# A change to a kernel

A Trainium2 kernel in Tile for eight cores. Each change is traced through the code before it is run; then its result is given, and at the end why.

## The inputs

From the reference program:

~~~python
kernel_name = 'mk_seq_preln_d1_jaxref_r8_c82277'
_drawn_inputs = setup_float32
def setup_float32(seed: int=0):
    np.random.seed(seed)
    _w = jnp.asarray
    def _L0_attn_setup():
        import jax, jax.numpy as jnp
        import numpy as np
        D_ATT_IN = 128
        NUM_HEADS = 16
        D_Q = 64
        D_V = 64
        D_MODEL = 128
        def _trunc_normal(key, shape, std):
            return jax.random.truncated_normal(key, -3.0, 3.0, shape, dtype=jnp.float32) * std
        key = jax.random.key(0)
        k_x, k_q, k_k, k_v, k_o = jax.random.split(key, 5)
        def init_w(k, out_f, in_f):
            s = np.sqrt(2.0 / (in_f + out_f))
            return _trunc_normal(k, (out_f, in_f), s)
        return {'in_features': jax.random.normal(k_x, (4, 256, D_ATT_IN), dtype=jnp.float32), 'w_q': init_w(k_q, NUM_HEADS * D_Q, D_ATT_IN), 'w_k': init_w(k_k, NUM_HEADS * D_Q, D_ATT_IN), 'w_v': init_w(k_v, NUM_HEADS * D_V, D_ATT_IN), 'w_o': init_w(k_o, D_MODEL, NUM_HEADS * D_V)}
    _L0_attn_in = _L0_attn_setup()
    def _L0_ffn_setup():
        import jax, jax.numpy as jnp
        import numpy as np
        E, K, D, H = (8, 2, 128, 256)
        B, S = (1, 128)
        def _grouped_swiglu(x_sorted, counts, w1, w2, w3):
            if hasattr(jax.lax, 'ragged_dot'):
                gs = counts.astype(jnp.int32)
                h = jax.nn.silu(jax.lax.ragged_dot(x_sorted, w1, gs)) * jax.lax.ragged_dot(x_sorted, w3, gs)
                return jax.lax.ragged_dot(h, w2, gs)
            pos = jnp.arange(x_sorted.shape[0])
            eid = jnp.searchsorted(jnp.cumsum(counts), pos, side='right')
            out = jnp.zeros((x_sorted.shape[0], w2.shape[-1]), x_sorted.dtype)
            for e in range(w1.shape[0]):
                xm = jnp.where((eid == e)[:, None], x_sorted, 0.0)
                he = jax.nn.silu(xm @ w1[e]) * (xm @ w3[e])
                out = out + he @ w2[e]
            return out
        key = jax.random.key(0)
        k0, k1, k2, k3, k4 = jax.random.split(key, 5)
        sD = 1.0 / np.sqrt(D)
        sH = 1.0 / np.sqrt(H)
        return {'hidden_states': jax.random.normal(k0, (B, S, D), jnp.float32), 'gate_w': jax.random.normal(k1, (E, D), jnp.float32) * sD, 'w1': jax.random.normal(k2, (E, D, H), jnp.float32) * sD, 'w2': jax.random.normal(k3, (E, H, D), jnp.float32) * sH, 'w3': jax.random.normal(k4, (E, D, H), jnp.float32) * sD}
    _L0_ffn_in = _L0_ffn_setup()
    _d = {'L0_attn_in_features': _L0_attn_in['in_features'], 'L0_attn_w_q': _L0_attn_in['w_q'], 'L0_attn_w_k': _L0_attn_in['w_k'], 'L0_attn_w_v': _L0_attn_in['w_v'], 'L0_attn_w_o': _L0_attn_in['w_o'], 'L0_ffn_gate_w': _L0_ffn_in['gate_w'], 'L0_ffn_w1': _L0_ffn_in['w1'], 'L0_ffn_w2': _L0_ffn_in['w2'], 'L0_ffn_w3': _L0_ffn_in['w3']}
    _x0 = _d['L0_attn_in_features']
    _d['L0_attn_in_features'] = jax.random.normal(jax.random.fold_in(jax.random.key(0), 1), (4, 1024, 128), dtype=_x0.dtype)
    del _x0
    return _d
def setup_float32(seed=0):
    import zlib
    import numpy as np
    out = dict(_drawn_inputs(seed))
    spreads = {}
    factors = {}
    for name, (base, spread) in spreads.items():
        noise = np.random.default_rng([zlib.crc32(name.encode()), seed]).standard_normal(out[name].shape)
        drawn = base * np.exp(spread * noise) if base else spread * noise
        out[name] = jnp.asarray(drawn.astype(out[name].dtype))
    for name, factor in factors.items():
        out[name] = (out[name] * factor).astype(out[name].dtype)
    return out
def setup_inputs():
    return {k: jnp.asarray(v).astype(jnp.bfloat16) for k, v in setup_float32(0).items()}
~~~

## The kernel

This version passes the check below.

~~~python
from contextlib import ExitStack
import concourse.bass as bass
from concourse import mybir
F32 = mybir.dt.float32
BF16 = mybir.dt.bfloat16
AF = mybir.ActivationFunctionType
OP = mybir.AluOpType
AX = mybir.AxisListType
ET = mybir.EngineType
NEG = -1e30
def input_shard_spec():
    return {"L0_attn_in_features": (("core_a", "core_b"), None, None)}
def kernel(tc, ins, outs):
    nc = tc.nc
    x = ins["L0_attn_in_features"]
    wq, wk, wv, wo = (ins["L0_attn_w_" + c] for c in "qkvo")
    gw, w1, w2, w3 = (ins["L0_ffn_" + c] for c in ("gate_w", "w1", "w2", "w3"))
    out = outs[0]
    act = nc.scalar.activation
    mm = nc.tensor.matmul
    vec, pool = nc.vector, nc.gpsimd
    with ExitStack() as es:
        cp = es.enter_context(tc.sbuf_pool(name="const", bufs=1))
        wp = es.enter_context(tc.sbuf_pool(name="work", bufs=10))
        psM = es.enter_context(tc.psum_pool(name="psM", bufs=1))
        psO = es.enter_context(tc.psum_pool(name="psO", bufs=2))
        psE = es.enter_context(tc.psum_pool(name="psE", bufs=3))
        psS = es.enter_context(tc.psum_pool(name="psS", bufs=2))
        xall = cp.tile([128, 4, 2, 128], BF16, name="xall")
        xr = x[0].rearrange("(t p r) d -> p t r d", t=4, r=2)
        wqs = cp.tile([128, 8, 128], BF16, name="wqs")
        wks = cp.tile([128, 8, 128], BF16, name="wks")
        wvs = cp.tile([128, 8, 128], BF16, name="wvs")
        wos = cp.tile([128, 128, 8], BF16, name="wos")
        gws = cp.tile([128, 128], BF16, name="gws")
        w1s = cp.tile([128, 8, 128, 2], BF16, name="w1s")
        w3s = cp.tile([128, 8, 128, 2], BF16, name="w3s")
        w2s = cp.tile([128, 8, 2, 128], BF16, name="w2s")
        xq = cp.tile([128, 4, 128], BF16, name="xq")
        xn = cp.tile([128, 8, 128], BF16, name="xn")
        xnT = cp.tile([128, 8, 128], BF16, name="xnT")
        A = cp.tile([128, 128], BF16, name="A")
        B = cp.tile([128, 128], BF16, name="B")
        woT = cp.tile([128, 8, 128], BF16, name="woT")
        gwT = cp.tile([128, 8], BF16, name="gwT")
        QT = cp.tile([128, 4, 128], BF16, name="QT")
        V = cp.tile([128, 8, 132], BF16, name="V")
        eps = cp.tile([128, 1], F32, name="eps")
        mhalf = cp.tile([128, 2], F32, name="mhalf")
        zero = cp.tile([128, 512], BF16, name="zero")
        ident = cp.tile([128, 128], BF16, name="ident")
        maskS = cp.tile([128, 2, 128], BF16, name="maskS")
        maskT = cp.tile([128, 2, 128], BF16, name="maskT")
        x1 = cp.tile([128, 4, 128], F32, name="x1")
        xn2 = cp.tile([128, 4, 128], BF16, name="xn2")
        xn2T = cp.tile([128, 4, 128], BF16, name="xn2T")
        wr = cp.tile([128, 4, 8], BF16, name="wr")
        rsm = cp.tile([128, 4], F32, name="rsm")
        every = cp.tile([128, 4, 8, 128], BF16, name="every")
        def bank(pl, tag, shape, dt=F32):
            return pl.tile(shape, dt, name=tag)
        def dummy(n, ap):
            for _ in range(n):
                mm(ap, zero[:, 0:128], zero[:], start=True, stop=True, skip_group_check=True)
        nc.scalar.preload_act_table_set("natural_log_exp_and_others")
        nc.sync.dma_start(out=xall[:, 0:2], in_=xr[:, 0:2])
        nc.scalar.dma_start(out=xall[:, 2:4], in_=xr[:, 2:4])
        nc.sync.dma_start(out=wks[:], in_=wk.rearrange("(p c) i -> p c i", c=8))
        nc.scalar.dma_start(out=wqs[:], in_=wq.rearrange("(p c) i -> p c i", c=8))
        nc.sync.dma_start(out=wos[:], in_=wo.rearrange("m (p c) -> m p c", c=8))
        nc.sync.dma_start(out=wvs[:], in_=wv.rearrange("(p c) i -> p c i", c=8))
        vec.memset(zero[:], 0.0)
        vec.memset(eps[:], 1e-5)
        vec.memset(V[:, :, 128:129], 1.0)
        vec.memset(gws[:], 0.0)
        nc.sync.dma_start(out=gws[0:8, :], in_=gw[:, :])
        nc.sync.dma_start(out=w1s[:], in_=w1.rearrange("e d (p c) -> d e p c", c=2))
        nc.sync.dma_start(out=w3s[:], in_=w3.rearrange("e d (p c) -> d e p c", c=2))
        nc.sync.dma_start(out=w2s[:], in_=w2.rearrange("e (p c) d -> p e c d", c=2))
        group = [list(range(8))]
        cc = es.enter_context(tc.collective(replica_groups=group, shared_outs=[every[:]], sems=4))
        xblk = [xall[:, j // 2, j % 2] for j in range(8)]
        with tc.manual_schedule(engines={ET.PE, ET.Activation, ET.DVE, ET.Pool}):
            h_ac = nc.scalar.snap(nc.scalar.partition_id() % 2, min_val=0, max_val=1)
            pool.memset(ident[:], 0.0)
            pool.affine_select(
                out=ident[:], in_=ident[:], compare_op=OP.not_equal, fill=1.0, base=0, pattern=[[-1, 128]], channel_multiplier=1
            )
            h_pl = pool.snap(pool.partition_id() % 2, min_val=0, max_val=1)
            mwS = cp.tile([128, 129], BF16, name="mwS")
            mwT = cp.tile([128, 129], BF16, name="mwT")
            pool.memset(mwS[:], 0.0)
            pool.affine_select(
                out=mwS[:], in_=mwS[:], compare_op=OP.is_ge, fill=NEG, base=0, pattern=[[-1, 129]], channel_multiplier=1
            )
            pool.memset(mwT[:], 0.0)
            pool.affine_select(
                out=mwT[:], in_=mwT[:], compare_op=OP.is_ge, fill=NEG, base=-1, pattern=[[1, 129]], channel_multiplier=-1
            )
            pool.tensor_copy(maskS[:, 0], mwS[:, 0:128])
            pool.tensor_copy(maskS[:, 1], mwS[:, bass.ds(1 - h_pl, 128)])
            pool.tensor_copy(maskT[:, 0], mwT[:, 1:129])
            pool.tensor_copy(maskT[:, 1], mwT[:, bass.ds(h_pl, 128)])
            pool.memset(mhalf[:], -0.5)
            st1 = cp.tile([128, 8, 6], F32, name="st1")
            mv1 = cp.tile([128, 8, 2], F32, name="mv1")
            ls1 = cp.tile([128, 8], F32, name="ls1")
            rs1 = cp.tile([128, 8], F32, name="rs1")
            def stats(js):
                for j in js:
                    vec.bn_stats(out=st1[:, j], in_=xblk[j])
            def aggr(js):
                for j in js:
                    vec.bn_aggr(out=mv1[:, j], in_=st1[:, j])
            def rstd(hf):
                c = slice(4 * hf, 4 * hf + 4)
                act(ls1[:, c], mv1[:, c, 1], AF.Ln, bias=eps[:])
                act(rs1[:, c], ls1[:, c], AF.Exp, scale=-0.5)
            nm1 = cp.tile([128, 8], F32, name="nm1")
            def shift(hf):
                c = slice(4 * hf, 4 * hf + 4)
                vec.scalar_tensor_tensor(nm1[:, c], mv1[:, c, 0], -1.0, rs1[:, c], OP.mult, OP.mult)
            def norm(e, js):
                for j in js:
                    e.tensor_scalar(xn[:, j], xblk[j], rs1[:, j : j + 1], nm1[:, j : j + 1], OP.mult, OP.add)
            a_ps = bank(psO, "o", [128, 128])
            wt0 = bank(psO, "o", [128, 512])
            dummy(9, wt0[:])
            stats(range(0, 4))
            aggr(range(0, 4))
            rstd(0)
            stats(range(4, 7))
            shift(0)
            norm(pool, (3,))
            norm(vec, (0, 1))
            act(xn[:, 2], xblk[2], AF.Identity, scale=rs1[:, 2:3], bias=nm1[:, 2:3])
            stats((7,))
            aggr(range(4, 8))
            for c in range(8):
                mm(a_ps[:], wqs[:, c], wks[:, c], start=c == 0, stop=c == 7)
            act(A[:], a_ps[:], AF.Copy, scale=1.0 / 32.0)
            t0 = bank(psM, "m", [128, 4, 128], BF16)
            for j in (0, 1, 2, 3):
                nc.tensor.transpose(t0[:, j], xn[:, j], ident[:])
            vec.tensor_copy(xnT[:, 0:4], t0[:])
            rstd(1)
            q0 = bank(psE, "e", [128, 2, 2, 128])
            mm(q0[:].rearrange("d t r q -> d (t r q)"), A[:], xnT[:, 0:4], start=True, stop=True)
            def q_copy(hf, q):
                nc.scalar.copy(
                    QT[:, 2 * hf : 2 * hf + 2], q[:, :, bass.ds(h_ac, 1), :].rearrange("d t a q -> d t (a q)")
                )
            q_copy(0, q0)
            shift(1)
            norm(pool, (7,))
            norm(vec, (4, 5, 6))
            pool.tensor_copy(xq[:], xall[:, :, bass.ds(h_pl, 1), :].rearrange("p t a d -> p t (a d)"))
            def scores(t, b):
                nk = 2 * t + 2
                n = min(4, nk - b)
                last = b + n == nk
                s = bank(psS, "s", [128, 4, 128])
                mm(s[:, 0:n], QT[:, t], xnT[:, b : b + n], start=True, stop=not last)
                if last:
                    mm(s[:, n - 2 : n], ident[:], maskS[:], start=False, stop=True)
                return s
            mx = cp.tile([128, 4, 4], F32, name="mx")
            ngm = cp.tile([128, 4], BF16, name="ngm")
            def rowmax(t, b, s, j0=0, n=None):
                n = n or min(4, 2 * t + 2 - b)
                i = b // 4 if n == 4 or t == 2 else (b + j0) // 2
                dst = mx[:, t, i : i + 1] if t >= 2 else ngm[:, t : t + 1]
                vec.tensor_reduce(dst, s[:, j0 : j0 + n].rearrange("q j k -> q (j k)"), AX.X, OP.max, negate=True)
            def rowmin(t, n):
                vec.tensor_reduce(ngm[:, t : t + 1], mx[:, t, 0:n], AX.X, OP.min)
            def scores_t(t, b):
                nk = 2 * t + 2
                n = min(4, nk - b)
                st = bank(psE, "e", [128, 4, 128])
                for j in range(n):
                    mm(st[:, j], xnT[:, b + j], QT[:, t], start=j == 0, stop=False, skip_group_check=True)
                if b + n == nk:
                    mm(st[:, n - 2 : n], ident[:], maskT[:], start=False, stop=False, skip_group_check=True)
                return st
            def sub_max(t, b, st):
                n = min(4, 2 * t + 2 - b)
                mm(
                    st[:, 0:n],
                    ngm[:, t : t + 1].to_broadcast([128, 128]),
                    ident[:].unsqueeze(1).to_broadcast([128, n, 128]),
                    start=False,
                    stop=True,
                    skip_group_check=True,
                )
            pts = [cp.tile([128, 2 * t + 2, 128], BF16, name="pt%d" % t) for t in range(4)]
            def probs(t, b, st):
                n = min(4, 2 * t + 2 - b)
                act(pts[t][:, b : b + n], st[:, 0:n], AF.Exp)
            def attend(t):
                nk = 2 * t + 2
                o = bank(psO, "o", [128, 129])
                for j in range(nk):
                    mm(o[:], pts[t][:, j], V[:, j, 0:129], start=j == 0, stop=j == nk - 1)
                return o
            rds = [cp.tile([128, 1], F32, name="rd%d" % t) for t in range(4)]
            def denom(t, o):
                vec.reciprocal(rds[t][:], o[:, 128:129])
            def residual(t, o):
                vec.scalar_tensor_tensor(x1[:, t], o[:, 0:128], rds[t][:], xq[:, t], OP.mult, OP.add)
            def values(j0):
                v = bank(psM, "m", [128, 4, 128])
                for j in range(4):
                    mm(v[:, j], xnT[:, j0 + j], B[:], start=j == 0, stop=j == 3, skip_group_check=True)
                nc.scalar.copy(V[:, j0 : j0 + 4, 0:128], v[:])
            wa_ps = bank(psM, "m", [128, 4, 128], BF16)
            for c in range(4):
                nc.tensor.transpose(wa_ps[:, c], wos[:, :, c], ident[:])
            wb_ps = bank(psO, "o", [128, 4, 128], BF16)
            for c in range(4):
                nc.tensor.transpose(wb_ps[:, c], wos[:, :, 4 + c], ident[:])
            s0 = scores(0, 0)
            vec.tensor_copy(woT[:, 0:4], wa_ps[:])
            nc.scalar.copy(woT[:, 4:8], wb_ps[:])
            t1 = bank(psO, "o", [128, 4, 128], BF16)
            for j in range(4):
                nc.tensor.transpose(t1[:, j], xn[:, 4 + j], ident[:])
            s1 = scores(1, 0)
            rowmax(0, 0, s0)
            vec.tensor_copy(xnT[:, 4:8], t1[:])
            rowmax(1, 0, s1)
            b_ps = bank(psO, "o", [128, 128])
            for c in range(8):
                mm(b_ps[:], wvs[:, c], woT[:, c], start=c == 0, stop=c == 7)
            nc.scalar.copy(B[:], b_ps[:])
            q1 = bank(psE, "e", [128, 2, 2, 128])
            mm(q1[:].rearrange("d t r q -> d (t r q)"), A[:], xnT[:, 4:8], start=True, stop=True)
            q_copy(1, q1)
            st0 = scores_t(0, 0)
            sub_max(0, 0, st0)
            probs(0, 0, st0)
            g_ps = bank(psO, "o", [128, 128], BF16)
            nc.tensor.transpose(g_ps[:], gws[:], ident[:])
            vec.tensor_copy(gwT[:], g_ps[:, 0:8])
            s2a = scores(2, 0)
            rowmax(2, 0, s2a)
            values(0)
            s2b = scores(2, 4)
            rowmax(2, 4, s2b)
            st1_ = scores_t(1, 0)
            sub_max(1, 0, st1_)
            probs(1, 0, st1_)
            s3a = scores(3, 0)
            o0 = attend(0)
            rowmin(2, 2)
            denom(0, o0)
            rowmax(3, 0, s3a, 0, 2)
            residual(0, o0)
            st2a = scores_t(2, 0)
            sub_max(2, 0, st2a)
            st2b = scores_t(2, 4)
            sub_max(2, 4, st2b)
            probs(2, 0, st2a)
            probs(2, 4, st2b)
            s3b = scores(3, 4)
            st2 = cp.tile([128, 4, 6], F32, name="st2")
            mv2 = cp.tile([128, 4, 2], F32, name="mv2")
            rs2 = cp.tile([128, 4], F32, name="rs2")
            def ln2_stat(t):
                vec.bn_stats(out=st2[:, t], in_=x1[:, t])
            def ln2_aggr(t):
                vec.bn_aggr(out=mv2[:, t], in_=st2[:, t])
            def ln2_rstd(t0, n):
                c = slice(t0, t0 + n)
                if t0 == 0:
                    act(rs2[:, c], mv2[:, c, 1], AF.Ln, bias=eps[:])
                    act(rs2[:, c], rs2[:, c], AF.Exp, scale=-0.5)
                else:
                    pool.tensor_scalar(rs2[:, c], mv2[:, c, 1], 1e-5, None, OP.add)
                    pool.tensor_tensor(rs2[:, c], rs2[:, c], mhalf[:, 0:n], OP.pow)
            def ln2_apply(t0, n):
                for t in range(t0, t0 + n):
                    vec.tensor_scalar(xn2[:, t], x1[:, t], mv2[:, t, 0:1], rs2[:, t : t + 1], OP.subtract, OP.mult)
            def ln2_turn(t0, n, copy):
                tt = bank(psM, "m", [128, n, 128], BF16)
                for u in range(n):
                    nc.tensor.transpose(tt[:, u], xn2[:, t0 + u], ident[:])
                copy(xn2T[:, t0 : t0 + n], tt[:])
            def logits(t0, n):
                l = bank(psM, "m", [128, n, 8])
                for u in range(n):
                    mm(l[:, u], xn2T[:, t0 + u], gwT[:], start=u == 0, stop=u == n - 1, skip_group_check=True)
                return l
            top = cp.tile([128, 4, 8], F32, name="top")
            df = cp.tile([128, 4, 8], F32, name="df")
            sl = cp.tile([128, 4, 8], F32, name="sl")
            th = cp.tile([128, 4, 8], F32, name="th")
            dn = cp.tile([128, 4, 8], F32, name="dn")
            ex = cp.tile([128, 4, 8], F32, name="ex")
            def route_max(t0, n, l):
                for u in range(n):
                    vec.max(out=top[:, t0 + u], in_=l[:, u])
            def route_cmp(t0, n, l):
                c = slice(t0, t0 + n)
                vec.tensor_tensor(df[:, c], l[:], top[:, c, 0:1].to_broadcast([128, n, 8]), OP.subtract)
                vec.tensor_tensor(sl[:, c], l[:], top[:, c, 1:2].to_broadcast([128, n, 8]), OP.is_ge)
            def route_a(t0, n, l):
                route_max(t0, n, l)
                route_cmp(t0, n, l)
            def route_exp(t0, n):
                c = slice(t0, t0 + n)
                if t0 == 0:
                    act(ex[:, c], df[:, c], AF.Exp)
                else:
                    act(th[:, c], df[:, c], AF.Tanh, scale=0.5)
                    act(dn[:, c], th[:, c], AF.Copy, scale=-1.0, bias=1.0)
            def route_b(t0, n):
                c = slice(t0, t0 + n)
                if t0 == 0:
                    vec.tensor_tensor(wr[:, c], ex[:, c], sl[:, c], OP.mult)
                    return
                vec.reciprocal(dn[:, c], dn[:, c])
                pool.tensor_scalar(th[:, c], th[:, c], 1.0, None, OP.add)
                pool.tensor_tensor(ex[:, c], th[:, c], dn[:, c], OP.mult)
                pool.tensor_tensor(wr[:, c], ex[:, c], sl[:, c], OP.mult)
            def route_sum(hf):
                c = slice(2 * hf, 2 * hf + 2)
                vec.tensor_reduce(rsm[:, c], ex[:, c], AX.X, OP.add)
                vec.reciprocal(rsm[:, c], rsm[:, c])
            dg = [cp.tile([128, 8, 128], BF16, name="dg%d" % t) for t in range(4)]
            xw = [cp.tile([128, 8, 128], BF16, name="xw%d" % t) for t in range(4)]
            def diag(t, e0, e1, e):
                n = e1 - e0
                e.tensor_tensor(
                    dg[t][:, e0:e1],
                    ident[:].unsqueeze(1).to_broadcast([128, n, 128]),
                    wr[:, t, e0:e1].unsqueeze(2).to_broadcast([128, n, 128]),
                    OP.mult,
                )
            def weigh(t, e0, e1, copy, pre=0, where=(psE, "e")):
                ps = bank(*where, [128, 4, 128])
                dummy(pre, ps[:].rearrange("p e q -> p (e q)"))
                n = e1 - e0
                mm(ps[:, 0:n], xn2[:, t], dg[t][:, e0:e1], start=True, stop=True)
                copy(xw[t][:, e0:e1], ps[:, 0:n])
            rowmax(3, 0, s3a, 2, 2)
            ln2_stat(0)
            rowmax(3, 4, s3b, 0, 2)
            ln2_aggr(0)
            ln2_rstd(0, 1)
            rowmax(3, 4, s3b, 2, 2)
            rowmin(3, 4)
            o1 = attend(1)
            denom(1, o1)
            ln2_apply(0, 1)
            values(4)
            st3a = scores_t(3, 0)
            st3b = scores_t(3, 4)
            sub_max(3, 0, st3a)
            sub_max(3, 4, st3b)
            probs(3, 0, st3a)
            probs(3, 4, st3b)
            residual(1, o1)
            ln2_turn(0, 1, vec.tensor_copy)
            ln2_stat(1)
            o2 = attend(2)
            l0 = logits(0, 1)
            route_max(0, 1, l0)
            denom(2, o2)
            route_cmp(0, 1, l0)
            route_exp(0, 1)
            nc.scalar.preload_act_table_set("silu_and_others")
            ln2_aggr(1)
            ln2_rstd(1, 1)
            residual(2, o2)
            route_b(0, 1)
            o3 = attend(3)
            denom(3, o3)
            def up(t, k, ws, rhs, pl, tag):
                h = bank(pl, tag, [128, 2, 2, 128])
                for e in range(2):
                    for c in range(2):
                        mm(
                            h[:, e, c],
                            ws[:, 2 * k + e, :, c],
                            rhs(2 * k + e),
                            start=e == 0 and c == 0,
                            stop=e == 1 and c == 1,
                            skip_group_check=True,
                        )
                return h
            def up1(t, k):
                h = up(t, k, w1s, lambda e: xn2T[:, t], psE, "e")
                s = wp.tile([128, 2, 2, 128], BF16, name="s")
                act(s[:], h[:], AF.Silu)
                return s
            def up3(t, k):
                return up(t, k, w3s, lambda e: xw[t][:, e], psS, "s")
            def gate(h, s):
                g = wp.tile([128, 2, 2, 128], BF16, name="g")
                vec.tensor_tensor(g[:], h[:], s[:], OP.mult)
                return g
            def down(y, k, g):
                for e in range(2):
                    for c in range(2):
                        mm(
                            y[:],
                            g[:, e, c],
                            w2s[:, 2 * k + e, c],
                            start=k == 0 and e == 0 and c == 0,
                            stop=k == 3 and e == 1 and c == 1,
                        )
            outv = out.rearrange("b (t p hh) d -> t p b (hh d)", t=4, hh=2)
            def finish(t, y):
                mine = cp.tile([128, 128], BF16, name="mine%d" % t)
                if t == 2:
                    yw = cp.tile([128, 128], F32, name="yw")
                    act(yw[:], y[:], AF.Copy, scale=rsm[:, t : t + 1])
                    pool.tensor_tensor(mine[:], yw[:], x1[:, t], OP.add)
                else:
                    vec.scalar_tensor_tensor(mine[:], y[:], rsm[:, t : t + 1], x1[:, t], OP.mult, OP.add)
                inc = cc.remote_dma_broadcast_einops(
                    every[:, t], mine[:], remote_sem=cc.sems[t], repeat="R p f -> S p R f"
                )
                cc.wait_inc(cc.sems[t], inc, acquire=[every[:, t]])
                nc.sync.dma_start(out=outv[t], in_=every[:, t].rearrange("p (b hh) d -> p b (hh d)", hh=2))
            state = {}
            def route2():
                route_a(2, 2, logits(2, 2))
                route_exp(2, 2)
            def route2b():
                route_b(2, 2)
                diag(2, 0, 4, pool)
                diag(2, 4, 8, pool)
                diag(3, 0, 4, pool)
                diag(3, 4, 8, pool)
            def spread(t, e0, where):
                ps = bank(*where, [128, 2, 128])
                for i in range(2):
                    e = e0 + i
                    mm(
                        ps[:, i],
                        wr[:, t, e : e + 1].to_broadcast([128, 128]),
                        ident[:],
                        start=i == 0,
                        stop=i == 1,
                        skip_group_check=True,
                    )
                vec.tensor_tensor(
                    xw[t][:, e0 : e0 + 2], ps[:], xn2T[:, t].unsqueeze(1).to_broadcast([128, 2, 128]), OP.mult
                )
            steps = [(t, k) for t in range(4) for k in range(4)]
            ss, gs, ys = {}, {}, {}
            sc = nc.scalar.copy
            M = (psM, "m")
            ss[0] = up1(*steps[0])
            spread(0, 0, (psS, "s"))
            diag(0, 4, 8, pool)
            residual(3, o3)
            ss[1] = up1(*steps[1])
            spread(0, 2, (psS, "s"))
            ln2_apply(1, 1)
            ln2_stat(2)
            ss[2] = up1(*steps[2])
            def first():
                ln2_stat(3)
                ln2_aggr(2)
                ln2_aggr(3)
                ln2_rstd(2, 2)
            def second():
                ln2_turn(1, 1, sc)
            def third():
                l1 = logits(1, 1)
                route_a(1, 1, l1)
                route_exp(1, 1)
            def fourth():
                ln2_apply(2, 2)
            def fifth():
                route_b(1, 1)
                diag(1, 0, 4, pool)
                diag(1, 4, 8, pool)
            between = {0: [second], 1: [third], 2: [fifth], 3: [fourth]}
            lead = {0: 4, 1: 5, 2: 7, 3: 8}
            hooks = {
                0: [first],
                1: [lambda: weigh(0, 4, 8, sc, where=M)],
                3: [lambda: ln2_turn(2, 2, sc), lambda: weigh(1, 0, 4, sc, where=M)],
                4: [lambda: weigh(1, 4, 8, sc, where=M)],
                5: [lambda: route_sum(0)],
                7: [lambda: weigh(2, 0, 4, sc, where=M)],
                8: [lambda: weigh(2, 4, 8, sc, where=M), lambda: route_sum(1)],
                10: [lambda: weigh(3, 0, 4, sc, where=M)],
                11: [lambda: weigh(3, 4, 8, sc, where=M)],
            }
            post = {3: [route2], 4: [route2b]}
            nxt = 3
            for i in range(len(steps) + 2):
                if i < len(steps):
                    t, k = steps[i]
                    h = up3(t, k)
                    for f in between.get(i, ()):
                        f()
                    gs[i] = gate(h, ss.pop(i))
                for f in hooks.get(i, ()):
                    f()
                while nxt < min(len(steps), lead.get(i, i + 5)):
                    ss[nxt] = up1(*steps[nxt])
                    nxt += 1
                if i >= 2:
                    t, k = steps[i - 2]
                    if k == 0:
                        ys[t] = bank(psO, "o", [128, 128])
                    down(ys[t], k, gs.pop(i - 2))
                    if k == 3:
                        finish(t, ys[t])
                for f in post.get(i, ()):
                    f()
~~~

## The check

Each version is built for the chip and then run in the instruction-level simulator with its race detector on. The run must end, and the outputs must be finite and agree with the reference within bounds. A version can fail by a data race, a semaphore race, a deadlock, NaN or inf, wrong values, a read of memory that it has not written, or a refusal by the build. The simulator fills memory that was never written with NaN and refuses most reads of bytes that still belong to an earlier tile. Tile gives a tile its slot at its first write; tiles of one tag take their slots in the order in which the code first writes them, while other ready work may be reordered; a deadlock over slots is found when the kernel is built.

## Change 1, to the kernel above

~~~diff
--- before.py
+++ after.py
@@ -22,9 +22,9 @@
     with ExitStack() as es:
         cp = es.enter_context(tc.sbuf_pool(name="const", bufs=1))
         wp = es.enter_context(tc.sbuf_pool(name="work", bufs=10))
-        psM = es.enter_context(tc.psum_pool(name="psM", bufs=1))
+        psM = es.enter_context(tc.psum_pool(name="psM", bufs=2))
         psO = es.enter_context(tc.psum_pool(name="psO", bufs=2))
-        psE = es.enter_context(tc.psum_pool(name="psE", bufs=3))
+        psE = es.enter_context(tc.psum_pool(name="psE", bufs=2))
         psS = es.enter_context(tc.psum_pool(name="psS", bufs=2))
         xall = cp.tile([128, 4, 2, 128], BF16, name="xall")
         xr = x[0].rearrange("(t p r) d -> p t r d", t=4, r=2)
@@ -320,8 +320,11 @@
                     return
                 vec.reciprocal(dn[:, c], dn[:, c])
                 pool.tensor_scalar(th[:, c], th[:, c], 1.0, None, OP.add)
+                pool.tensor_tensor(sl[:, c], th[:, c], sl[:, c], OP.mult)
+                pool.tensor_tensor(wr[:, c], sl[:, c], dn[:, c], OP.mult)
+            def route_ex(t0, n):
+                c = slice(t0, t0 + n)
                 pool.tensor_tensor(ex[:, c], th[:, c], dn[:, c], OP.mult)
-                pool.tensor_tensor(wr[:, c], ex[:, c], sl[:, c], OP.mult)
             def route_sum(hf):
                 c = slice(2 * hf, 2 * hf + 2)
                 vec.tensor_reduce(rsm[:, c], ex[:, c], AX.X, OP.add)
@@ -424,15 +427,6 @@
                 cc.wait_inc(cc.sems[t], inc, acquire=[every[:, t]])
                 nc.sync.dma_start(out=outv[t], in_=every[:, t].rearrange("p (b hh) d -> p b (hh d)", hh=2))
             state = {}
-            def route2():
-                route_a(2, 2, logits(2, 2))
-                route_exp(2, 2)
-            def route2b():
-                route_b(2, 2)
-                diag(2, 0, 4, pool)
-                diag(2, 4, 8, pool)
-                diag(3, 0, 4, pool)
-                diag(3, 4, 8, pool)
             def spread(t, e0, where):
                 ps = bank(*where, [128, 2, 128])
                 for i in range(2):
@@ -452,47 +446,61 @@
             ss, gs, ys = {}, {}, {}
             sc = nc.scalar.copy
             M = (psM, "m")
+            S = (psS, "s")
             ss[0] = up1(*steps[0])
-            spread(0, 0, (psS, "s"))
+            spread(0, 0, S)
             diag(0, 4, 8, pool)
-            residual(3, o3)
             ss[1] = up1(*steps[1])
-            spread(0, 2, (psS, "s"))
+            spread(0, 2, S)
             ln2_apply(1, 1)
-            ln2_stat(2)
-            ss[2] = up1(*steps[2])
-            def first():
+            def route1():
+                weigh(0, 4, 8, sc, where=M)
+                l1 = logits(1, 1)
+                route_max(1, 1, l1)
+                ln2_stat(2)
+                route_cmp(1, 1, l1)
+                route_exp(1, 1)
+            def route1b():
+                route_b(1, 1)
                 ln2_stat(3)
                 ln2_aggr(2)
                 ln2_aggr(3)
                 ln2_rstd(2, 2)
-            def second():
-                ln2_turn(1, 1, sc)
-            def third():
-                l1 = logits(1, 1)
-                route_a(1, 1, l1)
-                route_exp(1, 1)
-            def fourth():
-                ln2_apply(2, 2)
-            def fifth():
-                route_b(1, 1)
-                diag(1, 0, 4, pool)
                 diag(1, 4, 8, pool)
-            between = {0: [second], 1: [third], 2: [fifth], 3: [fourth]}
-            lead = {0: 4, 1: 5, 2: 7, 3: 8}
+                route_ex(1, 1)
+            def spread1():
+                spread(1, 0, M)
+                spread(1, 2, M)
+            def turn2():
+                ln2_turn(2, 2, sc)
+                weigh(1, 4, 8, sc, where=M)
+            def route2():
+                route_a(2, 2, logits(2, 2))
+                route_exp(2, 2)
+            def route2b():
+                route_b(2, 2)
+                diag(2, 4, 8, pool)
+                route_ex(2, 2)
+                diag(3, 0, 4, pool)
+                diag(3, 4, 8, pool)
+            def spread2():
+                spread(2, 0, M)
+                spread(2, 2, M)
+            between = {0: [lambda: ln2_turn(1, 1, sc)], 1: [route1], 3: [spread1]}
+            lead = {0: 3, 1: 4, 2: 6, 3: 7}
             hooks = {
-                0: [first],
-                1: [lambda: weigh(0, 4, 8, sc, where=M)],
-                3: [lambda: ln2_turn(2, 2, sc), lambda: weigh(1, 0, 4, sc, where=M)],
-                4: [lambda: weigh(1, 4, 8, sc, where=M)],
+                0: [lambda: residual(3, o3)],
+                1: [route1b],
+                3: [lambda: ln2_apply(2, 2)],
+                4: [turn2],
                 5: [lambda: route_sum(0)],
-                7: [lambda: weigh(2, 0, 4, sc, where=M)],
+                6: [spread2],
                 8: [lambda: weigh(2, 4, 8, sc, where=M), lambda: route_sum(1)],
                 10: [lambda: weigh(3, 0, 4, sc, where=M)],
                 11: [lambda: weigh(3, 4, 8, sc, where=M)],
             }
-            post = {3: [route2], 4: [route2b]}
-            nxt = 3
+            post = {4: [route2], 5: [route2b]}
+            nxt = 2
             for i in range(len(steps) + 2):
                 if i < len(steps):
                     t, k = steps[i]
@@ -502,7 +510,7 @@
                     gs[i] = gate(h, ss.pop(i))
                 for f in hooks.get(i, ()):
                     f()
-                while nxt < min(len(steps), lead.get(i, i + 5)):
+                while nxt < min(len(steps), lead.get(i, i + 4)):
                     ss[nxt] = up1(*steps[nxt])
                     nxt += 1
                 if i >= 2:
~~~

### Trace

1. The diff, hunk by hunk.
 - Pools: psM goes from 1 to 2 bufs and psE from 3 to 2 (tags "m" and "e").
 - `route_b`: Pool now writes `sl` in place and forms `wr` from `sl` and `dn`; the `ex` product moves to the new `route_ex`.
 - `route2` and `route2b` are removed at the old place and written again lower down.
 - Prologue: `residual(3, o3)`, `ln2_stat(2)` and `ss[2]` leave it.
 - New helpers `route1`, `route1b`, `spread1`, `turn2`, `spread2`; `dg[1][:,0:4]` and `dg[2][:,0:4]` are no longer built.
 - Tables `between`, `lead`, `hooks`, `post` are rewritten; `nxt` starts at 2 and the default lead is `i + 4`.

2. PSUM space. Each tag takes bufs banks: 2 + 2 + 2 + 2 = 8. The Trainium skill's PSUM page gives 8 banks of 2 KiB per partition. The largest tiles, [128,4,128] F32 and [128,2,2,128] F32, are 2048 bytes, one bank each. It fits exactly, as 1+2+3+2 did.

3. Does psE with two slots deadlock before the loop? The order of first writes is q0, q1, st0, st1_, st2a, st2b, st3a, st3b, then up1 tiles. st0 needs q0's slot, freed by `q_copy(0, q0)`; st1_ needs q1's, freed by `q_copy(1, q1)`; both come earlier in the code. st2a needs st0, read last by `probs(0, 0, st0)`. st2b needs st1_, read last by `probs(1, 0, st1_)`, before st2a is written. st3a and st3b need st2a and st2b, whose `probs(2, ...)` stand before `scores_t(3, 0)`. The pair st3a/st3b is open together, and two slots suffice. The first two up1 tiles follow `probs(3, 0)` and `probs(3, 4)`. Every release is earlier in code order than the write that needs it, so no cycle forms.

4. In the loop, `up1` writes h and at once reads it with `act(s[:], h[:], AF.Silu)`. No psE tile stays open across another, since every remaining `weigh` passes `where=M`.

5. psM in the loop. i=0: ln2_turn tile, read by `sc`. i=1: the weigh(0) tile read by `sc`, then l1, read by `route_max` and `route_cmp`. i=3: spread tiles, each read by its own `vec.tensor_tensor`. i=4: tt, weigh(1), and l in post. i=6: two spread tiles. i=8, 10 and 11: one weigh tile each, read by `sc`. Each has its last reader before the second next "m" tile, so two slots hold.

6. psS: `spread(0, 0, S)` needs s3a, last read by `rowmax(3, 0, s3a, 2, 2)`; `spread(0, 2, S)` needs s3b, last read by `rowmax(3, 4, s3b, 2, 2)`; both earlier. Inside the loop, up3's h is open while `between` runs, but `spread1` uses M, so h is followed only by its own gate.

7. psO with the moved residual: o3 stays open until hook 0. `ys[0]` is written at i=2 into o2's slot, whose `residual(2, o2)` is in the prologue. `ys[1]` at i=6 takes o3's slot, freed at i=0. `ys[2]` at i=10 needs ys[0], read by `finish(0)` at i=5. No block.

8. Could the new `route_b` give another weight? For t=1: `th = tanh(df/2)`, `dn = 1 - th`, then `vec.reciprocal` in place, then `th + 1`. `sl = th*sl`, and `wr = sl*dn` gives (1+th)/(1-th)*mask, the old product in another order. `route_ex` gives `ex = th*dn` from the same un-overwritten `th` and `dn`. `sl` is rewritten, but its slice has no later reader of the mask: `route_cmp(1, ...)` and `route_cmp(2, ...)` use disjoint columns. All are SBUF F32 operands on GpSimd, with wr in BF16 as before; PSUM is not touched. Output equals an input exactly in the in-place product, element for element on the same partition.

9. Is `ex` ready for its sums? `route_ex(1, 1)` is in hook 1, `route_sum(0)` in hook 5, `finish(0)` later in trip 5. `route_ex(2, 2)` is in post 5, `route_sum(1)` in hook 8, `finish(2)` at i=13. Writers come first.

10. The ln2 chain. Hook 0 writes `x1[:, 3]`; `ln2_stat(2)` runs in between 1 on x1[2] from `residual(2, o2)`; hook 1 runs `ln2_stat(3)`, both aggr, then Pool `ln2_rstd(2, 2)`. Hook 3 runs `ln2_apply(2, 2)`, reading `mv2` and `rs2` columns 2 and 3. Hook 4 turns both into `xn2T[:, 2:4]`. Post 4 takes logits from them. In order. For t=1, `ln2_apply(1, 1)` precedes the turn in between 0, and l1 follows in between 1.

11. Up1 by hand. Before the loop ss has 0 and 1. i=0 uses 0 and issues 2; i=1 uses 1, issues 3; i=2 uses 2, issues 4 and 5; i=3 issues 6; i=4 (bound 8) issues 7; i=5 (bound 9) issues 8; i=12 issues 15. Step i is always present when popped. Step 4 needs `xn2T[:, 1]`, written at i=0 and issued at i=2. Step 8 needs `xn2T[:, 2]`, written in hook 4 and issued at i=5. Step 12, issued at i=9, needs column 3 from the same hook. At most five `s` tiles are open, against ten bufs.

12. Are all `xw` blocks written before up3? 
 - t=0: 0..3 by the prologue spreads; 4..7 by `weigh(0, 4, 8)` in between 1, read at i=2. `diag(0, 4, 8, pool)` precedes.
 - t=1: `spread1` at i=3 writes 0..3, read at i=4 and 5; `wr[:, 1]` comes from hook 1. `weigh(1, 4, 8)` in hook 4 writes 4..7, read at i=6; `diag(1, 4, 8)` is in hook 1.
 - t=2: `spread2` in hook 6 writes 0..3, read at i=8; `wr` from post 5. `weigh(2, 4, 8)` in hook 8, read at i=10.
 - t=3: both diags in post 5, weighs in hooks 10 and 11, read at i=12 and i=14.
 The unbuilt `dg[1][:, 0:4]` and `dg[2][:, 0:4]` have no reader.

13. Spread in an M bank: `start=i == 0` clears bits over the bank, and the second matmul writes disjoint columns whose bits are clear, so it overwrites; the skill's PSUM page describes this idiom as sound. The value is wr[q,e]·xn2T[d,q], the same as `weigh` forms. The DVE product has one PSUM input only, within that page's limit.

14. Cross-engine order: the tiles remain Tile's, and the page-level order lists above contain no raw semaphore. The collective's `cc.sems[t]` code is untouched, and finish still runs for t = 0..3 in order. Nothing gained or lost a wait by hand.

15. Weighing: no fault was found. The riskiest access is `spread1` reading `wr[:, 1]` and writing `xw[1][:, 0:4]`; `route_b(1, 1)` in `route1b` at hook 1 and `between` 3 ahead of up3 at i=4 close it. The tightest resource is psE at two slots, closed by the `q_copy`, `probs` and `AF.Silu` reads ahead of each reuse. The version is expected to build, run to the end and agree with the reference.

Verdict before the run: it passes the check (chance of passing: 90 in 100).

### Result

The version passed the check.

## Why change 1 passed

A near version read memory that it had not written, or went out of bounds:

~~~text
concourse.bass_interp.WorkerFailure: Worker process crashed during simulation: 1 (exit code 1), 2 (exit code 1), 3 (exit code 1), 4 (exit code 1), 5 (exit code 1), 6 (exit code 1), 7 (exit code 1), 8 (exit code 1)
Worker 1 raised RuntimeError: Attempt to read data for sbuf tensor rsm_140 (id: 34) accessed memory that's uninitialized
(The other workers' errors are in this exception's `raised`, and on stderr.)
~~~

From that version to this one:

~~~diff
--- before.py
+++ after.py
@@ -494,5 +494,6 @@
                 3: [lambda: ln2_apply(2, 2)],
                 4: [turn2],
-                6: [lambda: route_sum(0), spread2],
+                5: [lambda: route_sum(0)],
+                6: [spread2],
                 8: [lambda: weigh(2, 4, 8, sc, where=M), lambda: route_sum(1)],
                 10: [lambda: weigh(3, 0, 4, sc, where=M)],
~~~

The version holds because every normaliser in `rsm` is written before `finish` reads it. `finish(t, ys[t])` runs when `i - 2` is a step with `k == 3`: trips 5, 9, 13 and 17. `finish(0)` reads `rsm[:, t : t + 1]` in `vec.scalar_tensor_tensor`. The only writer of columns 0 and 1 is `route_sum(0)`, listed as `5: [lambda: route_sum(0)]`. Within a trip the `hooks` loop stands before the `down`/`finish` block, so in trip 5 the write comes first. `route_sum(1)` in hook 8 precedes trips 13 and 17.

The near version listed `6: [lambda: route_sum(0), spread2]`. `finish(0)` in trip 5 then reads `rsm` one trip before anything writes it. The message names `rsm_140` as uninitialized but not the reader; it is that `finish(0)` instruction, since every other read of `rsm` in that version follows a write of its columns. Tile orders a read after the writes traced before it and cannot order it after a later one. The deciding rule, that unwritten memory may as a rule not be read, comes from the check and the message; the trip counts come from the code.

The split of `route_b` does not break the sum either: `route_exp(0, 1)` fills column 0 of `ex` before the loop, `route_ex(1, 1)` fills column 1 in hook 1, and `route_ex(2, 2)` fills columns 2 and 3 in post 5, ahead of hook 8.

The trace in hindsight. Step 9 decided it: "`route_sum(0)` in hook 5, `finish(0)` later in trip 5" is the ordering whose loss gave the near version's message, and it counts right. Step 15 ranked `spread1` as riskiest, while the printed failure sat in the `rsm` order that step 9 had closed. The pass settles the doubts over two psE slots, the in-place `sl` product and the unbuilt `dg[1][:, 0:4]` and `dg[2][:, 0:4]` for the simulator; the chip is not run. No step rested on left-out lines.

To carry over. When a schedule table of hooks is rewritten, compute the trip in which each consumer such as `finish` runs, and check that its producer's hook falls in an earlier trip, or in the same trip ahead of the consumer in the loop body.
